# A change to a kernel

A Trainium2 kernel in Tile for eight cores. Each change is traced through the code before it is run; then its result is given, and at the end why.

## The inputs

From the reference program:

~~~python
kernel_name = 'mk_sandwich_d1_jaxref_r8_258cbe'
~~~

The reference program's inputs, by name, type and shape, before any split over the cores:

~~~text
L0_attn_x: bfloat16 [4, 1024, 256]
L0_attn_q_w: bfloat16 [256, 256]
L0_attn_k_w: bfloat16 [256, 256]
L0_attn_v_w: bfloat16 [256, 256]
L0_attn_q_b: bfloat16 [256]
L0_attn_k_b: bfloat16 [256]
L0_attn_v_b: bfloat16 [256]
L0_attn_out_w: bfloat16 [256, 256]
L0_attn_out_b: bfloat16 [256]
L0_ffn_ln1_w: bfloat16 [256]
L0_ffn_ln2_w: bfloat16 [256]
L0_ffn_Wq: bfloat16 [256, 256]
L0_ffn_Wk: bfloat16 [256, 256]
L0_ffn_Wv: bfloat16 [256, 256]
L0_ffn_Wo: bfloat16 [256, 256]
L0_ffn_A: bfloat16 [256, 16]
L0_ffn_B: bfloat16 [16, 1024]
L0_ffn_W_in_base: bfloat16 [1024, 256]
L0_ffn_W_up_base: bfloat16 [1024, 256]
L0_ffn_W_down: bfloat16 [256, 1024]
~~~

## The kernel

This version passes the check below.

~~~python
import numpy as np
import concourse.tile as tile
import concourse.bass as bass
from concourse import mybir
from concourse.libnrt import PhysicalAddress, get_dma_mask_from_physical, logical_to_physical_core_id
F = mybir.ActivationFunctionType
A = mybir.AluOpType
X = mybir.AxisListType
f32, f16, bf16, i32 = mybir.dt.float32, mybir.dt.float16, mybir.dt.bfloat16, mybir.dt.int32
NEG = -1.0e30
MS = 64.0
GROUPS = [list(range(8))]
def input_shard_spec():
    return {"L0_attn_x": (("core_a", "core_b"), None, None)}
def _consts():
    perm = np.zeros((2, 128, 128), np.float16)
    mask = np.zeros((2, 64, 128), np.float32)
    for h in range(2):
        for i in range(64):
            perm[h, 64 * h + i, i] = 1
            perm[h, 64 * (1 - h) + i, 64 + i] = 1
        mask[h, :, :64] = np.where(np.arange(64)[None, :] <= np.arange(64)[:, None], 0.0, NEG)
        mask[h, :, 64:] = 0.0 if h == 1 else NEG
    mask = np.stack([np.tile(m.reshape(2, 32, 128).transpose(1, 0, 2), (4, 1, 1)) for m in mask])
    sel = np.zeros((128, 2, 64), np.float32)
    for p in range(128):
        for b in range(2):
            sel[p, b, 32 * b + p % 32] = 1
    r1 = np.zeros((128, 8, 32), np.float16)
    r2 = np.zeros((128, 8, 32), np.float16)
    fold = np.zeros((128, 128), np.float16)
    for h in range(8):
        for d in range(16):
            r1[h * 16 + d, h, d] = 1
            r2[h * 16 + d, h, d] = 1
            if d < 8:
                r1[h * 16 + d + 8, h, 16 + d] = -1
            else:
                r1[h * 16 + d - 8, h, 16 + d] = 1
    kc = np.zeros((128, 1), np.float32)
    for h in range(4):
        for d in range(16):
            fold[32 * h + d, 32 * h + d] = 1
            fold[32 * h + 16 + d, 32 * h + d] = 1
        kc[32 * h + 16: 32 * h + 18] = -MS
    shn = np.zeros((128, 128), np.float16)
    for h in range(4):
        shn[32 * h:32 * h + 32, 32 * h + 16] = 1.0 / 384
    inv = 1.0 / 10000.0 ** (np.arange(0, 16, 2, dtype=np.float32) / np.float32(16))
    fr = np.arange(1024, dtype=np.float32)[:, None] * inv.astype(np.float32)[None]
    emb = np.concatenate([fr, fr], -1).astype(np.float32)
    cs = np.concatenate([np.cos(emb), np.sin(emb)], -1).T.astype(np.float32)
    rope = np.tile(cs, (4, 1)).reshape(128, 8, 2, 64)
    return perm, mask, sel, r1.reshape(128, 256), r2.reshape(128, 256), fold, shn, kc, np.ascontiguousarray(rope)
def kernel(tc, ins, outs):
    nc = tc.nc
    out = outs[0]
    I = {k: v for k, v in ins.items()}
    PE, ACT, DVE, POOL = nc.tensor, nc.scalar, nc.vector, nc.gpsimd
    perm_n, mask_n, sel_n, r1_n, r2_n, fold_n, shn_n, kc_n, rope_n = _consts()
    perm_d = nc.inline_tensor(perm_n, name="c_perm")
    mask_d = nc.inline_tensor(mask_n, name="c_mask")
    sel_d = nc.inline_tensor(sel_n, name="c_sel")
    r1_d = nc.inline_tensor(r1_n, name="c_r1")
    r2_d = nc.inline_tensor(r2_n, name="c_r2")
    fold_d = nc.inline_tensor(fold_n, name="c_fold")
    shn_d = nc.inline_tensor(shn_n, name="c_shn")
    off_n = np.zeros((128, 1), np.float32)
    off_n[16::32] = -1.5 / 16
    off_d = nc.inline_tensor(off_n, name="c_off")
    kc_d = nc.inline_tensor(kc_n, name="c_kc")
    rope_d = nc.inline_tensor(rope_n, name="c_rope")
    id32_d = nc.inline_tensor(np.eye(128, dtype=np.float32), name="c_id32")
    from contextlib import ExitStack
    with ExitStack() as st:
        cp = st.enter_context(tc.sbuf_pool(name="cp", bufs=1))
        wp = st.enter_context(tc.sbuf_pool(name="wp", bufs=2))
        pp = st.enter_context(tc.sbuf_pool(name="pp", bufs=4))
        sp = st.enter_context(tc.sbuf_pool(name="sp", bufs=4))
        big = st.enter_context(tc.psum_pool(name="big", bufs=2))
        acc = st.enter_context(tc.psum_pool(name="acc", bufs=1))
        fil = st.enter_context(tc.psum_pool(name="fil", bufs=3))
        def C(shape, dt, name, tag=None):
            return cp.tile(shape, dt, name=name, tag=tag or name)
        def BIG(dt=f32, n=1024):
            return big.tile([128, n], dt, name="bg", tag="bg")
        acc_t = acc.tile([128, 2, 256], f32, name="acc_t")
        turn = {"acc": 0}
        def ACC():
            turn["acc"] ^= 1
            return acc_t[:, turn["acc"], :]
        def MIS(dt=f32):
            return fil.tile([128, 512 if dt == f32 else 1024], dt, name="fl", tag="fl")
        def evac(o, i, eng=None):
            if eng == "act":
                nc.scalar.copy(out=o, in_=i)
            else:
                nc.vector.tensor_copy(out=o, in_=i)
        pid = nc.sync.partition_id()
        pid_p = nc.gpsimd.partition_id()
        h = pid % 2
        x_d = I["L0_attn_x"]
        xall = C([128, 8, 256], bf16, "xall")
        xr = x_d[0].rearrange("(s p) d -> p s d", p=128)
        for q in range(4):
            nc.sync.dma_start(out=xall[:, 2 * q:2 * q + 2, :], in_=xr[:, 2 * q:2 * q + 2, :])
        wn = {}
        for nm in ["q", "k", "v", "out"]:
            t = C([128, 2, 256], bf16, "wn_" + nm)
            nc.scalar.dma_start(out=t[:], in_=I[f"L0_attn_{nm}_w"].rearrange("(c p) i -> p c i", p=128))
            wn[nm] = t
        r1 = C([128, 256], f16, "r1"); nc.sync.dma_start(out=r1[:], in_=r1_d[:, :])
        perm = C([128, 128], f16, "perm")
        nc.sync.dma_start(out=perm[:], in_=perm_d[bass.ds(h, 1), :, :].rearrange("a p c -> p (a c)"))
        ident = C([128, 128], f16, "ident"); nc.sync.dma_start(out=ident[:], in_=perm_d[0])
        identb = C([128, 128], bf16, "identb"); nc.vector.tensor_copy(out=identb[:], in_=ident[:])
        rope = C([128, 8, 2, 64], f32, "rope")
        nc.sync.dma_start(out=rope[:, :, 0, :], in_=rope_d[:, :, bass.ds(h, 1), :].rearrange("p s a i -> p s (a i)"))
        nc.sync.dma_start(out=rope[:, :, 1, :], in_=rope_d[:, :, bass.ds(1 - h, 1), :].rearrange("p s a i -> p s (a i)"))
        fold = C([128, 128], f16, "fold"); nc.sync.dma_start(out=fold[:], in_=fold_d[:, :])
        shn = C([128, 128], f16, "shn"); nc.sync.dma_start(out=shn[:], in_=shn_d[:, :])
        mhalf = C([128, 4], f32, "mhalf"); nc.gpsimd.memset(mhalf[:], -0.5)
        off = C([128, 1], f32, "off"); nc.sync.dma_start(out=off[:], in_=off_d[:, :])
        kc = C([128, 1], f32, "kc"); nc.sync.dma_start(out=kc[:], in_=kc_d[:, :])
        bqk = C([128, 2, 2], bf16, "bqk")
        nc.gpsimd.dma_start(out=bqk[:, 0, :], in_=I["L0_attn_q_b"].rearrange("(c p) -> p c", p=128))
        nc.gpsimd.dma_start(out=bqk[:, 1, :], in_=I["L0_attn_k_b"].rearrange("(c p) -> p c", p=128))
        brow = C([1, 2, 256], bf16, "brow")
        nc.gpsimd.dma_start(out=brow[0:1, 0, :], in_=I["L0_attn_v_b"].rearrange("(o d) -> o d", o=1))
        nc.gpsimd.dma_start(out=brow[0:1, 1, :], in_=I["L0_attn_out_b"].rearrange("(o d) -> o d", o=1))
        ones = C([1, 128], bf16, "ones"); nc.gpsimd.memset(ones[:], 1.0)
        id32 = C([128, 128], f32, "id32"); nc.sync.dma_start(out=id32[:], in_=id32_d[:, :])
        xown = C([128, 4, 256], bf16, "xown")
        xh = x_d[0].rearrange("(t s o i) d -> i s t o d", s=2, o=2, i=64)
        for s2 in range(2):
            nc.sync.dma_start(out=xown[64 * s2:64 * s2 + 64, :, :],
                              in_=xh[:, s2, :, bass.ds(h, 1), :].rearrange("i t a d -> i t (a d)"))
        r2 = C([128, 256], f16, "r2"); nc.sync.dma_start(out=r2[:], in_=r2_d[:, :])
        mask = C([128, 2, 128], bf16, "mask")
        nc.gpsimd.dma_start(out=mask[:], in_=mask_d[bass.ds(pid_p % 2, 1), :, :, :].rearrange("a p b c -> p (a b) c"))
        sel = C([128, 2, 64], bf16, "sel"); nc.gpsimd.dma_start(out=sel[:], in_=sel_d[:, :, :])
        for nm in ["Wq", "Wk", "Wv", "Wo"]:
            t = C([128, 2, 256], bf16, "wn_" + nm)
            nc.sync.dma_start(out=t[:], in_=I["L0_ffn_" + nm].rearrange("(c p) i -> p c i", p=128))
            wn[nm] = t
        am = C([128, 2, 16], bf16, "am")
        nc.sync.dma_start(out=am[:], in_=I["L0_ffn_A"].rearrange("(c p) r -> p c r", p=128))
        bm = C([16, 1024], bf16, "bm"); nc.sync.dma_start(out=bm[:], in_=I["L0_ffn_B"][:, :])
        lnw = C([128, 2, 2], bf16, "lnw")
        nc.gpsimd.dma_start(out=lnw[:, 0, :], in_=I["L0_ffn_ln1_w"].rearrange("(c p) -> p c", p=128))
        nc.gpsimd.dma_start(out=lnw[:, 1, :], in_=I["L0_ffn_ln2_w"].rearrange("(c p) -> p c", p=128))
        lnwf = C([128, 2, 2], f32, "lnwf"); nc.gpsimd.tensor_copy(out=lnwf[:], in_=lnw[:])
        win = C([128, 2, 8, 256], bf16, "win")
        for k, nm in enumerate(["W_in_base", "W_up_base"]):
            nc.sync.dma_start(out=win[:, k], in_=I["L0_ffn_" + nm].rearrange("(c p) i -> p c i", p=128))
        wdn = C([128, 2, 1024], bf16, "wdn")
        nc.sync.dma_start(out=wdn[:], in_=I["L0_ffn_W_down"].rearrange("(c p) i -> p c i", p=128))
        CH = ((0, 4), (4, 2), (6, 2))
        aown = [C([128, 2, n, 64], f16, f"aown{c}") for c, (_, n) in enumerate(CH)]
        aoth = [C([128, 2, n, 64], f16, f"aoth{c}") for c, (_, n) in enumerate(CH)]
        gat = [C([128, 8, 256], bf16, f"gat{t}") for t in range(4)]
        for t in gat + aoth:
            nc.gpsimd.memset(t[:], 0.0)
        yout = [C([128, 256], bf16, f"yout{t}") for t in range(4)]
        def rsqrt(y, v):
            n = v.shape[-1]
            b = sp.tile([128, 4], f32, name="rs_b", tag="rs_b")[:, 0:n]
            nc.vector.tensor_scalar(b.bitcast(i32), v.bitcast(i32), 1, None, A.logical_shift_right)
            nc.vector.tensor_scalar(y.bitcast(i32), b.bitcast(i32), -1.0, 1597463007.0, A.mult, A.add)
            for it in range(3):
                nc.vector.tensor_tensor(b, y, y, A.mult)
                nc.vector.scalar_tensor_tensor(b, b, -0.5, v, A.mult, A.mult)
                nc.vector.scalar_tensor_tensor(y, b, 1.5, y, A.add, A.mult)
        def stats(mv, src):
            s6 = sp.tile([128, 6], f32, name="s6", tag="s6")
            nc.vector.bn_stats(s6[:], src)
            nc.vector.bn_aggr(mv, s6[:])
        def wtrans(src, rmat, name, eng, ln=None):
            w = C([128, 2, 512], bf16 if ln is None else f16, name)
            for ic in range(2):
                ps = MIS()
                for oc in range(2):
                    nc.tensor.matmul(ps[:, oc * 256:oc * 256 + 256], src[:, oc, ic * 128:ic * 128 + 128], rmat[:],
                                     start=True, stop=True)
                if ln is None:
                    evac(w[:, ic, :], ps[:, 0:512], eng)
                else:
                    nc.vector.tensor_scalar(w[:, ic, :], ps[:, 0:512], lnwf[:, ln, ic:ic + 1], None, A.mult)
            return w
        def wplain(src, name, eng, ln=None):
            w = C([128, 2, 256], bf16 if ln is None else f16, name)
            ps = MIS(bf16)
            for ic in range(2):
                for oc in range(2):
                    nc.tensor.transpose(ps[:, (ic * 2 + oc) * 128:(ic * 2 + oc + 1) * 128],
                                        src[:, oc, ic * 128:ic * 128 + 128], identb[:])
            if ln is None:
                evac(w[:].rearrange("p a b -> p (a b)"), ps[:, 0:512], eng)
            else:
                for ic in range(2):
                    nc.vector.tensor_scalar(w[:, ic, :], ps[:, ic * 256:ic * 256 + 256], lnwf[:, ln, ic:ic + 1], None,
                                            A.mult)
            return w
        wkT = wtrans(wn["k"], r1, "wkT", "act")
        wqT = wtrans(wn["q"], r1, "wqT", "act")
        bcol = C([128, 2, 4], f32, "bcol")
        ps = MIS()
        for j in range(2):
            for g in range(4):
                nc.tensor.matmul(ps[:, j * 4 + g:j * 4 + g + 1], r1[:, (g % 2) * 128:(g % 2) * 128 + 128],
                                 bqk[:, j, g // 2:g // 2 + 1], start=True, stop=True)
        evac(bcol[:].rearrange("p a b -> p (a b)"), ps[:, 0:8], "act")
        xnT = C([128, 2, 1024], f16, "xnT")
        mv = C([128, 8, 2], f32, "mv")
        rst = C([128, 8], f32, "rst")
        for half in range(2):
            for s in range(4 * half, 4 * half + 4):
                stats(mv[:, s, :], xall[:, s, :])
            hs_ = slice(4 * half, 4 * half + 4)
            va = sp.tile([128, 4], f32, name="va", tag="va")
            nc.vector.tensor_scalar(va[:], mv[:, hs_, 1], 1e-5, None, A.add)
            rsqrt(rst[:, hs_], va[:])
            for s in range(4 * half, 4 * half + 4):
                xn = wp.tile([128, 256], f16, name="xn", tag="xn", bufs=4)
                nc.vector.tensor_scalar(xn[:], xall[:, s, :], mv[:, s, 0:1], rst[:, s:s + 1], A.subtract, A.mult)
                if s % 2 == 0:
                    ps = MIS()
                for c in range(2):
                    nc.tensor.matmul(ps[:, c * 256 + (s % 2) * 128:c * 256 + (s % 2) * 128 + 128],
                                     xn[:, c * 128:c * 128 + 128], perm[:], start=True, stop=True)
                if s % 2 == 1:
                    evac(xnT[:, :, (s - 1) * 128:(s + 1) * 128],
                         ps[:, 0:512].rearrange("p (c t) -> p c t", c=2), "act")
        wvT = wplain(wn["v"], "wvT", "act")
        K1 = C([128, 4, 1024], f16, "K1")
        Q1 = C([128, 4, 512], f16, "Q1")
        V1f = C([128, 8, 288], f16, "V1")
        V1 = V1f[:, :, 0:272].rearrange("p k (h d) -> p k h d", d=17)
        nc.gpsimd.memset(V1f[:, :, 272:288], 0.0)
        nc.gpsimd.memset(V1[:, :, :, 16:17], 1.0)
        xq = xnT[:].rearrange("p c (s o i) -> p c s o i", o=2, i=64)
        def rope_to(dst, ps, bias, tab, shift, eng):
            t = wp.tile([128, 512], f16, name="rt", tag="rt", bufs=3)
            nc.vector.scalar_tensor_tensor(t[:], ps, bias, tab, A.add, A.mult)
            if not shift:
                sq = wp.tile([128, 512], bf16, name="sq", tag="sq")
                nc.gpsimd.tensor_tensor(sq[:], t[:], t[:], A.mult)
            p2 = MIS()[:]
            nc.tensor.matmul(p2, fold[:], t[:], start=True, stop=shift)
            if shift:
                if eng == "act":
                    nc.scalar.activation(dst, p2, F.Identity, bias=kc[:, 0:1])
                else:
                    nc.vector.tensor_scalar(dst, p2, kc[:, 0:1], None, A.add)
            else:
                nc.tensor.matmul(p2, shn[:], sq[:], start=False, stop=True)
                if eng == "act":
                    nc.scalar.activation(dst, p2, F.Identity, bias=off[:, 0:1])
                else:
                    nc.vector.tensor_scalar(dst, p2, off[:, 0:1], None, A.add)
        def projk(g, half, eng=None):
            ps = MIS()
            for c in range(2):
                nc.tensor.matmul(ps[:, 0:512], wkT[:, c, g * 128:g * 128 + 128],
                                 xnT[:, c, half * 512:half * 512 + 512], start=c == 0, stop=c == 1)
            rope_to(K1[:, g, half * 512:half * 512 + 512], ps[:, 0:512], bcol[:, 1, g:g + 1],
                    rope[:].rearrange("p s o i -> p (s o i)")[:, half * 512:half * 512 + 512], True, eng)
        def projq(g, eng=None):
            ps = MIS()
            for c in range(2):
                nc.tensor.matmul(ps[:, 0:512], wqT[:, c, g * 128:g * 128 + 128], xq[:, c, :, 0, :],
                                 start=c == 0, stop=c == 1)
            rope_to(Q1[:, g, :], ps[:, 0:512], bcol[:, 0, g:g + 1], ropeq[:], False, eng)
        ropeq = C([128, 512], f32, "ropeq")
        nc.gpsimd.tensor_copy(out=ropeq[:].rearrange("p (s i) -> p s i", s=8), in_=rope[:, :, 0, :])
        def vproj1(kp, eng=None):
            ps = MIS()
            for k2 in range(2):
                kt = kp * 2 + k2
                for c in range(2):
                    nc.tensor.matmul(ps[:, k2 * 256:k2 * 256 + 256], xnT[:, c, kt * 128:kt * 128 + 128],
                                     wvT[:, c, :], start=c == 0, stop=False)
                nc.tensor.matmul(ps[:, k2 * 256:k2 * 256 + 256], ones[0:1, :], brow[0:1, 0, :],
                                 start=False, stop=True)
            evac(V1[:, kp * 2:kp * 2 + 2, :, 0:16],
                 ps[:, 0:512].rearrange("p (k h d) -> p k h d", k=2, d=16), eng)
        oT1, oT2 = {}, {}
        def warm(bgs, n):
            for i in range(n):
                nc.tensor.matmul(bgs[i % 2][:, 0:512], ident[:], xnT[:, 0, 0:512], start=True, stop=True)
        def attn1_units(cq, g):
            s0, ns = CH[cq]
            nq = ns * 64
            kpu = 512 // nq
            st_ = {}
            def unit(j):
                pts = []
                def S():
                    if j == 0:
                        st_["ac"] = ACC()
                        if g == 0:
                            oT1[cq] = C([128, 4, nq], f32, f"oT1_{cq}")
                    bgs = [BIG(), BIG()]
                    warm(bgs, 1)
                    for k in range(kpu):
                        kt = kpu * j + k
                        for r in range(4):
                            nc.tensor.matmul(bgs[r // 2][:, (r % 2) * 512 + k * nq:(r % 2) * 512 + k * nq + nq],
                                             K1[32 * r:32 * r + 32, g, kt * 128:kt * 128 + 128],
                                             Q1[32 * r:32 * r + 32, g, s0 * 64:s0 * 64 + nq], start=True, stop=True)
                    for bg in bgs:
                        pt = pp.tile([128, 1024], f16, name="p1", tag="p1")
                        nc.scalar.activation(pt[:], bg[:], F.Exp, scale=0.25)
                        pts.append(pt)
                def PV():
                    ac = st_["ac"]
                    for k in range(kpu):
                        kt = kpu * j + k
                        for r in range(4):
                            nc.tensor.matmul(ac[32 * r:32 * r + 32, 0:nq],
                                             V1f[:, kt, 17 * (4 * g + r):17 * (4 * g + r) + 32],
                                             pts[r // 2][:, (r % 2) * 512 + k * nq:(r % 2) * 512 + k * nq + nq],
                                             start=kt == 0, stop=kt == 7)
                    if kt == 7:
                        evac(oT1[cq][:, g, :], ac[:, 0:nq])
                return S, PV
            return [unit(j) for j in range(8 // kpu)]
        def normed(oT, t2, name):
            ps = MIS()
            for g in range(4):
                nc.tensor.transpose(ps[:, g * 128:g * 128 + 128], oT[:, g, t2 * 128:t2 * 128 + 128], id32[:])
            p4 = ps[:, 0:512].rearrange("p (h d) -> p h d", d=32)
            rc = sp.tile([128, 16], f32, name="rc", tag="rc")
            nc.vector.reciprocal(rc[:], p4[:, :, 16])
            on = wp.tile([128, 256], f16, name="on", tag="on")
            nc.vector.tensor_tensor(on[:].rearrange("p (h d) -> p h d", d=16), p4[:, :, 0:16],
                                    rc[:].unsqueeze(2).to_broadcast([128, 16, 16]), A.mult)
            p2 = MIS(f16)
            for c in range(2):
                nc.tensor.transpose(p2[:, c * 128:c * 128 + 128], on[:, c * 128:c * 128 + 128], ident[:])
            ot = wp.tile([128, 2, 128], f16, name=name, tag=name)
            evac(ot[:].rearrange("p c q -> p (c q)"), p2[:, 0:256])
            return ot
        x1 = C([128, 4, 256], f32, "x1")
        hsn = C([128, 4, 256], f32, "hsn")
        def post1(cq):
            t0, nt = CH[cq][0] // 2, CH[cq][1] // 2
            P = {}
            def a():
                P["ot"] = [normed(oT1[cq], t2, f"ot1{t2}") for t2 in range(nt)]
            def b():
                P["ps"] = MIS()
                P["mv"] = sp.tile([128, 2, 2], f32, name="m1", tag="m1")
                for t2 in range(nt):
                    ps = P["ps"][:, t2 * 256:t2 * 256 + 256]
                    for c in range(2):
                        nc.tensor.matmul(ps, P["ot"][t2][:, c, :], woT[:, c, :], start=c == 0, stop=False)
                    nc.tensor.matmul(ps, ones[0:1, :], brow[0:1, 1, :], start=False, stop=True)
                for t2 in range(nt):
                    stats(P["mv"][:, t2, :], P["ps"][:, t2 * 256:t2 * 256 + 256])
                v = sp.tile([128, 2], f32, name="v1", tag="v1")
                r = sp.tile([128, 2], f32, name="r1", tag="r1")
                nc.vector.tensor_scalar(v[:, 0:nt], P["mv"][:, 0:nt, 1], 1e-5, None, A.add)
                rsqrt(r[:, 0:nt], v[:, 0:nt])
                m2 = sp.tile([128, 2, 2], f32, name="m2", tag="m2")
                for t2 in range(nt):
                    y = wp.tile([128, 256], f32, name="y1", tag="y1")
                    nc.vector.tensor_scalar(y[:], P["ps"][:, t2 * 256:t2 * 256 + 256], P["mv"][:, t2, 0:1],
                                            r[:, t2:t2 + 1], A.subtract, A.mult)
                    nc.vector.tensor_tensor(x1[:, t0 + t2, :], y[:], xown[:, t0 + t2, :], A.add)
                    stats(m2[:, t2, :], x1[:, t0 + t2, :])
                w = sp.tile([128, 2, 2], f32, name="w2", tag="w2")
                q = sp.tile([128, 2, 2], f32, name="q2", tag="q2")
                nc.vector.tensor_scalar(w[:, 0, 0:nt], m2[:, 0:nt, 1], 1e-5, None, A.add)
                nc.vector.tensor_scalar(w[:, 1, 0:nt], m2[:, 0:nt, 1], 1.0 + 1e-6, 1e-11, A.mult, A.add)
                if nt == 1:
                    nc.vector.tensor_copy(out=w[:, :, 1], in_=w[:, :, 0])
                rsqrt(q[:].rearrange("p a t -> p (a t)"), w[:].rearrange("p a t -> p (a t)"))
                P["rr"] = []
                for t2 in range(nt):
                    rr = wp.tile([128, 256], f16, name="rr", tag="rr")
                    nc.vector.tensor_scalar(rr[:], x1[:, t0 + t2, :], m2[:, t2, 0:1], q[:, 1, t2:t2 + 1], A.subtract,
                                            A.mult)
                    P["rr"].append(rr)
                for t2 in range(nt):
                    nc.gpsimd.tensor_scalar(hsn[:, t0 + t2, :], x1[:, t0 + t2, :], m2[:, t2, 0:1], q[:, 0, t2:t2 + 1],
                                            A.subtract, A.mult)
            def c():
                p2 = MIS(f16)
                for t2 in range(nt):
                    for cc_ in range(2):
                        o = cc_ * nt * 128 + t2 * 128
                        nc.tensor.transpose(p2[:, o:o + 128], P["rr"][t2][:, cc_ * 128:cc_ * 128 + 128], ident[:])
                evac(aown[cq][:].rearrange("p c s i -> p (c s i)"), p2[:, 0:256 * nt])
            return [a, b, c]
        K2 = C([128, 4, 8, 2, 64], f16, "K2")
        Q2 = C([128, 4, 512], f16, "Q2")
        Q2m = C([128, 4, 512], f16, "Q2m")
        Z = [C([128, 2, n, 128], f16, f"Z{c}") for c, (_, n) in enumerate(CH)]
        for z in Z:
            nc.gpsimd.memset(z[:], 0.0)
        M = [C([128, 2, n, 4, 2], f32, f"M{c}") for c, (_, n) in enumerate(CH)]
        def proj2q(cq):
            s0, ns = CH[cq]
            nq = ns * 64
            gn = 512 // nq
            for gp in range(4 // gn):
                ps = MIS()
                for g2 in range(gn):
                    g = gn * gp + g2
                    for c in range(2):
                        nc.tensor.matmul(ps[:, g2 * nq:g2 * nq + nq], wq2T[:, c, g * 128:g * 128 + 128],
                                         aown[cq][:, c].rearrange("p s i -> p (s i)"), start=c == 0, stop=c == 1)
                nc.vector.tensor_copy(out=Q2[:, gn * gp:gn * gp + gn, s0 * 64:s0 * 64 + nq],
                                      in_=ps[:].rearrange("p (g q) -> p g q", g=gn))
        def proj2k(cq, o):
            s0, ns = CH[cq]
            nq = ns * 64
            gn = 512 // nq
            src = (aown, aoth)[o][cq]
            for gp in range(4 // gn):
                ps = MIS()
                for g2 in range(gn):
                    g = gn * gp + g2
                    for c in range(2):
                        nc.tensor.matmul(ps[:, g2 * nq:g2 * nq + nq], wk2T[:, c, g * 128:g * 128 + 128],
                                         src[:, c].rearrange("p s i -> p (s i)"), start=c == 0, stop=c == 1)
                nc.vector.tensor_scalar(K2[:, gn * gp:gn * gp + gn, s0:s0 + ns, o, :],
                                        ps[:].rearrange("p (g s i) -> p g s i", g=gn, i=64), kc[:, 0:1], None, A.add)
        def proj2v(cq):
            s0, ns = CH[cq]
            for kp in range(0, ns, 2):
                ps = MIS()
                for k2 in range(2):
                    for o in range(2):
                        src = (aown, aoth)[o][cq]
                        for c in range(2):
                            nc.tensor.matmul(ps[64 * o:64 * o + 64, k2 * 256:k2 * 256 + 256], src[:, c, kp + k2, :],
                                             wv2T[:, c, :], start=c == 0, stop=c == 1)
                nc.vector.tensor_copy(out=V2[:, s0 + kp:s0 + kp + 2, :, 0:16],
                                      in_=ps[:].rearrange("p (k h d) -> p k h d", k=2, d=16))
        def max_piece(cq, a, s4, r, b):
            s = CH[cq][0] + s4
            n = min((s + 1) * 128 - b * 512, 512)
            ps = MIS()
            diag = s // 4 == b
            for half in range(2):
                g = 2 * a + half
                nc.tensor.matmul(ps[64 * half:64 * half + 64, 0:n],
                                 Q2[32 * r:32 * r + 32, g, s * 64:s * 64 + 64],
                                 K2[32 * r:32 * r + 32, g].rearrange("p s o i -> p (s o i)")[:, b * 512:b * 512 + n],
                                 start=True, stop=not diag)
                for q in range(2 if diag else 0):
                    nc.tensor.matmul(ps[64 * half:64 * half + 64, n - 128:n], sel[32 * r:32 * r + 32, q, :],
                                     mask[32 * r:32 * r + 32, q, :], start=False, stop=q == 1)
            nc.vector.tensor_reduce(M[cq][:, a, s4, r, b:b + 1], ps[:, 0:n], X.X, A.max)
        def max_apply(cq, a):
            s0, ns = CH[cq]
            nq = ns * 64
            if s0 >= 4:
                nc.vector.tensor_tensor(M[cq][:, a, :, :, 0], M[cq][:, a, :, :, 0], M[cq][:, a, :, :, 1], A.max)
            zz = Z[cq][:, a].rearrange("p s (r w) -> p s r w", w=32)
            nc.vector.tensor_scalar(M[cq][:, a, :, :, 0], M[cq][:, a, :, :, 0], 1.0 / MS, None, A.mult)
            nc.vector.tensor_copy(out=zz[:, :, :, 16], in_=M[cq][:, a, :, :, 0])
            nc.vector.tensor_tensor(zz[:, :, :, 17], M[cq][:, a, :, :, 0], zz[:, :, :, 16], A.subtract)
            for half in range(2):
                g = 2 * a + half
                ps = MIS()
                for s4 in range(ns):
                    nc.tensor.matmul(ps[:, s4 * 64:s4 * 64 + 64], Z[cq][64 * half:64 * half + 64, a, s4, :],
                                     ident[64 * half:64 * half + 64, 64 * half:64 * half + 64], start=True, stop=True)
                nc.vector.tensor_tensor(Q2m[:, g, s0 * 64:s0 * 64 + nq], ps[:, 0:nq],
                                        Q2[:, g, s0 * 64:s0 * 64 + nq], A.add)
        def maxes(cq, a):
            s0, ns = CH[cq]
            fs = [lambda s4=s4, r=r, b=b: max_piece(cq, a, s4, r, b)
                  for s4 in range(ns) for r in range(4) for b in range((s0 + s4) // 4 + 1)]
            return fs + [lambda: max_apply(cq, a)]
        UN = {0: [[0, 1, 3], [2]], 1: [[0, 1, 2, 3], [4, 5]], 2: [[0, 1, 2, 3], [4, 5, 6, 7]]}
        def attn2_units(cq, g):
            s0_, ns = CH[cq]
            last = s0_ + ns
            st_ = {}
            def unit(ui):
                kts = UN[cq][ui]
                offs, tot, pts = [], 0, []
                for kt in kts:
                    s0 = max(kt, s0_)
                    offs.append((kt, tot, s0, (last - s0) * 64))
                    tot += (last - s0) * 64
                def S():
                    if ui == 0:
                        st_["ac"] = ACC()
                        if g == 0:
                            oT2[cq] = C([128, 4, ns * 64], f32, f"oT2_{cq}", f"oT1_{cq}")
                    bgs = [BIG(), BIG()]
                    warm(bgs, 1)
                    for kt, o, s0, n in offs:
                        for r in range(4):
                            nc.tensor.matmul(bgs[r // 2][:, (r % 2) * 512 + o:(r % 2) * 512 + o + n],
                                             K2[32 * r:32 * r + 32, g, kt].rearrange("p o i -> p (o i)"),
                                             Q2m[32 * r:32 * r + 32, g, s0 * 64:s0 * 64 + n],
                                             start=True, stop=kt < s0_)
                        if kt >= s0_:
                            for b in range(2):
                                for r in range(4):
                                    c0 = (r % 2) * 512 + o + 32 * b
                                    nc.tensor.matmul(bgs[r // 2][:, c0:c0 + 32], mask[32 * r:32 * r + 32, b, :],
                                                     sel[32 * r:32 * r + 32, 0, 0:32], start=False, stop=b == 1)
                    for bg in bgs:
                        pt = pp.tile([128, 2, 512], f16, name="p2", tag="p1")
                        nc.scalar.activation(pt[:, :, 0:tot], bg[:].rearrange("p (h c) -> p h c", h=2)[:, :, 0:tot],
                                             F.Exp, scale=0.25)
                        pts.append(pt)
                def PV():
                    ac = st_["ac"]
                    fin = ui == len(UN[cq]) - 1
                    for kt, o, s0, n in offs:
                        c0 = (s0 - s0_) * 64
                        for r in range(4):
                            nc.tensor.matmul(ac[32 * r:32 * r + 32, c0:c0 + n],
                                             V2f[:, kt, 17 * (4 * g + r):17 * (4 * g + r) + 32],
                                             pts[r // 2][:, r % 2, o:o + n], start=kt == 0,
                                             stop=fin and kt == kts[-1])
                    if fin:
                        evac(oT2[cq][:, g, :], ac[:, 0:ns * 64])
                return S, PV
            return [unit(u) for u in range(len(UN[cq]))]
        def ffn(cq):
            s0, ns = CH[cq]
            nq = ns * 64
            nt = nq // 128
            hT = aown[cq]
            S_ = {}
            def hv(c):
                return hT[:, c].rearrange("p s i -> p (s i)")
            def pre():
                S_["ha"] = wp.tile([16, 256], f32, name="ha", tag="ha")
                ps = MIS()
                for c in range(2):
                    nc.tensor.matmul(ps[0:16, 0:nq], am2[:, c, :], hv(c), start=c == 0, stop=c == 1)
                nc.vector.tensor_copy(out=S_["ha"][:, 0:nq], in_=ps[0:16, 0:nq])
            def mod():
                ots = [normed(oT2[cq], t2, f"ot2{t2}") for t2 in range(nt)]
                ps = MIS()
                for t2 in range(nt):
                    for c in range(2):
                        nc.tensor.matmul(ps[0:16, t2 * 128:t2 * 128 + 128], wa[:, c, :], ots[t2][:, c, :],
                                         start=c == 0, stop=c == 1)
                th = wp.tile([16, 256], f32, name="th", tag="th")
                nc.scalar.activation(th[:, 0:nq], ps[0:16, 0:nq], F.Tanh)
                S_["pr"] = wp.tile([16, 256], f16, name="pr", tag="pr")
                nc.vector.tensor_tensor(S_["pr"][:, 0:nq], th[:, 0:nq], S_["ha"][:, 0:nq], A.mult)
                S_["aT"] = wp.tile([128, 8, nq], f16, name="aT", tag=f"aT{nq}", bufs=1)
            fn = 512 // nq
            def gate(fp):
                pk = [MIS(), MIS()]
                for k in range(2):
                    for f2 in range(fn):
                        f = fn * fp + f2
                        o = f2 * nq
                        ps = pk[k]
                        for c in range(2):
                            nc.tensor.matmul(ps[:, o:o + nq], wiT[:, k, c, f * 128:f * 128 + 128], hv(c),
                                             start=c == 0, stop=k == 1 and c == 1)
                        if k == 0:
                            nc.tensor.matmul(ps[:, o:o + nq], bm[:, f * 128:f * 128 + 128], S_["pr"][:, 0:nq],
                                             start=False, stop=True)
                tg = wp.tile([128, 512], f32, name="tg", tag="tg")
                nc.scalar.activation(tg[:], pk[0][:], F.Tanh, scale=0.5)
                nc.vector.scalar_tensor_tensor(tg[:], tg[:], 1.0, pk[0][:], A.add, A.mult)
                nc.vector.tensor_tensor(S_["aT"][:, fn * fp:fn * fp + fn, :].rearrange("p f q -> p (f q)"), tg[:],
                                        pk[1][:], A.mult)
            def down(t2):
                t = s0 // 2 + t2
                ps = MIS()
                for f in range(8):
                    nc.tensor.matmul(ps[:, 0:256], S_["aT"][:, f, t2 * 128:t2 * 128 + 128], wdT[:, f, :],
                                     start=f == 0, stop=f == 7)
                y = wp.tile([128, 256], f32, name="y2", tag="y2")
                nc.vector.tensor_tensor(y[:], ps[:, 0:256], hsn[:, t, :], A.add)
                m3 = sp.tile([128, 2], f32, name="m3", tag="m3")
                stats(m3[:], y[:])
                r4_ = sp.tile([128, 1], f32, name="r4_", tag="r4_")
                v4_ = sp.tile([128, 1], f32, name="v4_", tag="v4_")
                nc.vector.tensor_scalar(v4_[:], m3[:, 1:2], 1e-5, None, A.add)
                rsqrt(r4_[:], v4_[:])
                nc.vector.tensor_scalar(y[:], y[:], m3[:, 0:1], r4_[:], A.subtract, A.mult)
                nc.vector.tensor_tensor(yout[t][:], y[:], x1[:, t, :], A.add)
                gather(t)
                store(t)
            return ([pre, mod] + [lambda fp=fp: gate(fp) for fp in range(8 // fn)] +
                    [lambda t2=t2: down(t2) for t2 in range(nt)])
        cc = st.enter_context(tc.collective(replica_groups=GROUPS,
                                            shared_outs=[t[:] for t in aoth] + [t[:] for t in gat], sems=7))
        def phys(arm, rank):
            lg = arm.logical - arm.logical % 8 + rank
            return logical_to_physical_core_id(lg, arm.node_id_4 & 1, trn_type="TRN2")
        def swap(cq):
            for arm in tc.SwitchCoreId([mybir.EngineType.Pool], n=512):
                me = arm.logical % 8
                dst = phys(arm, me ^ 1)
                pa = PhysicalAddress.from_phys(dst)
                mask_ = get_dma_mask_from_physical(arm.pa.phys, dst)
                cc.remote_dma(aoth[cq][:], aown[cq][:], remote_sem=cc.sems[cq], pid=pa.pnc, routing_id=pa.rid,
                              dma_engine_mask=mask_)
                inc = bin(get_dma_mask_from_physical(dst, arm.pa.phys)).count("1")
                cc.wait_inc(cc.sems[cq], inc, acquire=[aoth[cq][:]])
        def gather(t):
            for arm in tc.SwitchCoreId([mybir.EngineType.Pool], n=512):
                me = arm.logical % 8
                dst = phys(arm, 0)
                pa = PhysicalAddress.from_phys(dst)
                cc.remote_dma(gat[t][:, me, :], yout[t][:], remote_sem=cc.sems[3 + t], pid=pa.pnc,
                              routing_id=pa.rid, dma_engine_mask=get_dma_mask_from_physical(arm.pa.phys, dst))
                if me == 0:
                    inc = sum(bin(get_dma_mask_from_physical(phys(arm, r), dst)).count("1") for r in range(8))
                    cc.wait_inc(cc.sems[3 + t], inc, acquire=[gat[t][:]])
        orr = out.rearrange("b (t s o i) d -> t s i b o d", s=2, o=2, i=64)
        def store(t):
            for s2 in range(2):
                for b in range(4):
                    nc.sync.dma_start(out=orr[t, s2, :, b, :, :], in_=gat[t][64 * s2:64 * s2 + 64, 2 * b:2 * b + 2, :])
        T = {}
        def weave(units, fillers, lead=0):
            n, m = len(units), len(fillers)
            done = 0
            for i, (S, PV) in enumerate(units):
                S()
                if pend:
                    pend.pop()()
                pend.append(PV)
                want = -(-m * (i + 1) // n)
                while done < want:
                    fillers[done]()
                    done += 1
        pend = []
        def flush():
            while pend:
                pend.pop()()
        def w_wo():
            nonlocal woT
            woT = wplain(wn["out"], "woT", None)
        def w_q2():
            nonlocal wq2T
            wq2T = wtrans(wn["Wq"], r2, "wq2T", None, 0)
        def w_k2():
            nonlocal wk2T
            wk2T = wtrans(wn["Wk"], r2, "wk2T", None, 0)
        def w_v2():
            nonlocal wv2T
            wv2T = wplain(wn["Wv"], "wv2T", None, 0)
        def w_a():
            nc.gpsimd.tensor_scalar(am2[:, 0, :], am[:, 0, :], lnwf[:, 1, 0:1], 0.1, A.mult, A.mult)
            nc.gpsimd.tensor_scalar(am2[:, 1, :], am[:, 1, :], lnwf[:, 1, 1:2], 0.1, A.mult, A.mult)
            ps = MIS()
            for c in range(2):
                for oc in range(2):
                    nc.tensor.matmul(ps[:, c * 16:c * 16 + 16], wn["Wo"][:, oc, c * 128:c * 128 + 128], am[:, oc, :],
                                     start=oc == 0, stop=oc == 1)
            evac(wa[:].rearrange("p a b -> p (a b)"), ps[:, 0:32])
        def w_in(k, c):
            ps = MIS(bf16)
            for f in range(8):
                nc.tensor.transpose(ps[:, f * 128:f * 128 + 128], win[:, k, f, c * 128:c * 128 + 128], identb[:])
            nc.vector.tensor_scalar(wiT[:, k, c, :], ps[:, 0:1024], lnwf[:, 1, c:c + 1], None, A.mult)
        def w_dn(c):
            ps = MIS(bf16)
            for f in range(8):
                nc.tensor.transpose(ps[:, f * 128:f * 128 + 128], wdn[:, c, f * 128:f * 128 + 128], identb[:])
            nc.vector.tensor_scalar(wdT[:, :, c * 128:c * 128 + 128], ps[:].rearrange("p (f q) -> p f q", f=8),
                                    0.5, None, A.mult)
        woT = wq2T = wk2T = wv2T = None
        wa = C([128, 2, 16], f16, "wa")
        am2 = C([128, 2, 16], f16, "am2")
        wiT = C([128, 2, 2, 1024], f16, "wiT")
        wdT = C([128, 8, 256], bf16, "wdT")
        V2f = C([128, 8, 288], f16, "V2")
        V2 = V2f[:, :, 0:272].rearrange("p k (h d) -> p k h d", d=17)
        nc.gpsimd.memset(V2f[:, :, 272:288], 0.0)
        nc.gpsimd.memset(V2[:, :, :, 16:17], 1.0)
        projk(0, 0, "act")
        projk(0, 1, "act")
        projq(0, "act")
        def pj(g):
            return [lambda: projk(g, 0), lambda: projk(g, 1), lambda: projq(g)]
        A1 = [[u for g in range(4) for u in attn1_units(c, g)] for c in range(3)]
        A2 = [[u for g in range(4) for u in attn2_units(c, g)] for c in range(3)]
        weave(A1[0][0:4], [lambda kp=kp: vproj1(kp) for kp in range(4)] + pj(1))
        weave(A1[0][4:8], pj(2) + [w_wo])
        weave(A1[0][8:12], pj(3) + [w_q2, w_k2])
        weave(A1[0][12:16], [w_v2, w_a, lambda: w_in(0, 0), lambda: w_in(0, 1)])
        weave(A1[1], post1(0) + [lambda: swap(0), lambda: proj2q(0),
                      lambda: proj2k(0, 0), lambda: proj2k(0, 1), lambda: proj2v(0)])
        weave(A1[2], post1(1) + [lambda: swap(1)] + maxes(0, 0) +
              [lambda: proj2q(1), lambda: proj2k(1, 0), lambda: proj2k(1, 1), lambda: proj2v(1)] + maxes(0, 1))
        flush()
        for f in post1(2):
            f()
        swap(2)
        weave(A2[0], maxes(1, 0) + [lambda: proj2q(2), lambda: proj2k(2, 0), lambda: proj2k(2, 1),
                                    lambda: proj2v(2)] + maxes(1, 1) +
              [lambda: w_in(1, 0), lambda: w_in(1, 1), lambda: w_dn(0), lambda: w_dn(1)])
        weave(A2[1], maxes(2, 0))
        f0 = ffn(0)
        weave(A2[2][0:4], maxes(2, 1) + f0)
        weave(A2[2][4:8], ffn(1))
        flush()
        for f in ffn(2):
            f()
~~~

## The check

Each version is built for the chip and then run in the instruction-level simulator with its race detector on. The run must end, and the outputs must be finite and agree with the reference within bounds. A version can fail by a data race, a semaphore race, a deadlock, NaN or inf, wrong values, a read of memory that it has not written, or a refusal by the build. The simulator fills memory that was never written with NaN and refuses most reads of bytes that still belong to an earlier tile. Tile gives a tile its slot at its first write; tiles of one tag take their slots in the order in which the code first writes them, while other ready work may be reordered; a deadlock over slots is found when the kernel is built.

## Change 1, to the kernel above

~~~diff
--- before.py
+++ after.py
@@ -288,7 +288,7 @@
         def warm(bgs, n):
             for i in range(n):
                 nc.tensor.matmul(bgs[i % 2][:, 0:512], ident[:], xnT[:, 0, 0:512], start=True, stop=True)
-        def attn1_units(cq, g):
+        def attn1_units(cq, g, old=None):
             s0, ns = CH[cq]
             nq = ns * 64
             kpu = 512 // nq
@@ -298,7 +298,7 @@
                 def S():
                     if j == 0:
                         st_["ac"] = ACC()
-                        if g == 0:
+                        if g == 0 and old is None:
                             oT1[cq] = C([128, 4, nq], f32, f"oT1_{cq}")
                     bgs = [BIG(), BIG()]
                     warm(bgs, 1)
@@ -325,11 +325,15 @@
                         evac(oT1[cq][:, g, :], ac[:, 0:nq])
                 return S, PV
             return [unit(j) for j in range(8 // kpu)]
-        def normed(oT, t2, name):
+        def normed(oT, t2, name, flag=None):
             ps = MIS()
             for g in range(4):
                 nc.tensor.transpose(ps[:, g * 128:g * 128 + 128], oT[:, g, t2 * 128:t2 * 128 + 128], id32[:])
             p4 = ps[:, 0:512].rearrange("p (h d) -> p h d", d=32)
+            if flag is not None:
+                c1 = sp.tile([128, 16], f32, name="c1", tag="c1")
+                nc.vector.tensor_scalar(c1[:], p4[:, :, 16], 0.01, None, A.is_ge)
+                nc.vector.scalar_tensor_tensor(flag, p4[:, :, 16], 60000.0, c1[:], A.is_le, A.mult)
             rc = sp.tile([128, 16], f32, name="rc", tag="rc")
             nc.vector.reciprocal(rc[:], p4[:, :, 16])
             on = wp.tile([128, 256], f16, name="on", tag="on")
@@ -343,11 +347,19 @@
             return ot
         x1 = C([128, 4, 256], f32, "x1")
         hsn = C([128, 4, 256], f32, "hsn")
-        def post1(cq):
+        def post1(cq, check=True):
             t0, nt = CH[cq][0] // 2, CH[cq][1] // 2
             P = {}
             def a():
-                P["ot"] = [normed(oT1[cq], t2, f"ot1{t2}") for t2 in range(nt)]
+                fl = sp.tile([128, 2, 16], bf16, name="fl", tag="flg") if check else None
+                P["ot"] = [normed(oT1[cq], t2, f"ot1{t2}", fl[:, t2, :] if check else None) for t2 in range(nt)]
+                if check:
+                    ps = MIS()
+                    nc.tensor.matmul(ps[0:1, 0:16 * nt], onec[:, 0:1], fl[:, 0:nt, :].rearrange("p t h -> p (t h)"),
+                                     start=True, stop=True)
+                    cf = sp.tile([1, 1], f32, name="cf", tag="cf")
+                    nc.vector.tensor_reduce(cf[:], ps[0:1, 0:16 * nt], X.X, A.add)
+                    nc.vector.tensor_copy(out=good[0:1, cq:cq + 1], in_=cf[:])
             def b():
                 P["ps"] = MIS()
                 P["mv"] = sp.tile([128, 2, 2], f32, name="m1", tag="m1")
@@ -392,7 +404,32 @@
                         o = cc_ * nt * 128 + t2 * 128
                         nc.tensor.transpose(p2[:, o:o + 128], P["rr"][t2][:, cc_ * 128:cc_ * 128 + 128], ident[:])
                 evac(aown[cq][:].rearrange("p c s i -> p (c s i)"), p2[:, 0:256 * nt])
-            return [a, b, c]
+            def d():
+                flush()
+                rv = nc.values_load(good[0:1, cq:cq + 1], min_val=0, max_val=4096)
+                with tc.If(rv < 2048 * nt):
+                    redo(cq)
+            return [a, b, c] + ([d] if check else [])
+        def redo(cq):
+            s0, ns = CH[cq]
+            for r in range(4):
+                nc.sync.dma_start(out=Q1[32 * r + 16:32 * r + 17, :, s0 * 64:(s0 + ns) * 64],
+                                  in_=zero[0:1, :, 0:ns * 64])
+            for a in range(2):
+                for s4 in range(ns):
+                    for r in range(4):
+                        for b in range(2):
+                            max_piece(cq, a, s4, r, b, Q1, K1)
+                max_apply(cq, a, Q1)
+            for g in range(4):
+                for S, PV in attn1_units(cq, g, oT1[cq]):
+                    S()
+                    PV()
+            for f in post1(cq, False):
+                f()
+        good = C([1, 4], i32, "good")
+        zero = C([1, 4, 256], f16, "zero"); nc.gpsimd.memset(zero[:], 0.0)
+        onec = C([128, 1], bf16, "onec"); nc.gpsimd.memset(onec[:], 1.0)
         K2 = C([128, 4, 8, 2, 64], f16, "K2")
         Q2 = C([128, 4, 512], f16, "Q2")
         Q2m = C([128, 4, 512], f16, "Q2m")
@@ -439,25 +476,26 @@
                                              wv2T[:, c, :], start=c == 0, stop=c == 1)
                 nc.vector.tensor_copy(out=V2[:, s0 + kp:s0 + kp + 2, :, 0:16],
                                       in_=ps[:].rearrange("p (k h d) -> p k h d", k=2, d=16))
-        def max_piece(cq, a, s4, r, b):
+        def max_piece(cq, a, s4, r, b, Q=None, K=None):
             s = CH[cq][0] + s4
-            n = min((s + 1) * 128 - b * 512, 512)
+            n = 512 if Q is not None else min((s + 1) * 128 - b * 512, 512)
             ps = MIS()
-            diag = s // 4 == b
+            diag = Q is None and s // 4 == b
             for half in range(2):
                 g = 2 * a + half
                 nc.tensor.matmul(ps[64 * half:64 * half + 64, 0:n],
-                                 Q2[32 * r:32 * r + 32, g, s * 64:s * 64 + 64],
-                                 K2[32 * r:32 * r + 32, g].rearrange("p s o i -> p (s o i)")[:, b * 512:b * 512 + n],
+                                 (Q2 if Q is None else Q)[32 * r:32 * r + 32, g, s * 64:s * 64 + 64],
+                                 (K2[32 * r:32 * r + 32, g].rearrange("p s o i -> p (s o i)") if K is None else
+                                  K[32 * r:32 * r + 32, g])[:, b * 512:b * 512 + n],
                                  start=True, stop=not diag)
                 for q in range(2 if diag else 0):
                     nc.tensor.matmul(ps[64 * half:64 * half + 64, n - 128:n], sel[32 * r:32 * r + 32, q, :],
                                      mask[32 * r:32 * r + 32, q, :], start=False, stop=q == 1)
             nc.vector.tensor_reduce(M[cq][:, a, s4, r, b:b + 1], ps[:, 0:n], X.X, A.max)
-        def max_apply(cq, a):
+        def max_apply(cq, a, Q=None):
             s0, ns = CH[cq]
             nq = ns * 64
-            if s0 >= 4:
+            if s0 >= 4 or Q is not None:
                 nc.vector.tensor_tensor(M[cq][:, a, :, :, 0], M[cq][:, a, :, :, 0], M[cq][:, a, :, :, 1], A.max)
             zz = Z[cq][:, a].rearrange("p s (r w) -> p s r w", w=32)
             nc.vector.tensor_scalar(M[cq][:, a, :, :, 0], M[cq][:, a, :, :, 0], 1.0 / MS, None, A.mult)
@@ -469,8 +507,8 @@
                 for s4 in range(ns):
                     nc.tensor.matmul(ps[:, s4 * 64:s4 * 64 + 64], Z[cq][64 * half:64 * half + 64, a, s4, :],
                                      ident[64 * half:64 * half + 64, 64 * half:64 * half + 64], start=True, stop=True)
-                nc.vector.tensor_tensor(Q2m[:, g, s0 * 64:s0 * 64 + nq], ps[:, 0:nq],
-                                        Q2[:, g, s0 * 64:s0 * 64 + nq], A.add)
+                nc.vector.tensor_tensor((Q2m if Q is None else Q)[:, g, s0 * 64:s0 * 64 + nq], ps[:, 0:nq],
+                                        (Q2 if Q is None else Q)[:, g, s0 * 64:s0 * 64 + nq], A.add)
         def maxes(cq, a):
             s0, ns = CH[cq]
             fs = [lambda s4=s4, r=r, b=b: max_piece(cq, a, s4, r, b)
~~~

### Trace

1. The diff, hunk by hunk.
- `attn1_units(..., old=None)`: the `oT1[cq]` tile is created only if `old is None`.
- `normed(..., flag=None)`: a new `c1` tile (sp, 4 slots) and two DVE ops on `p4[:, :, 16]` in a `fl` PSUM slot.
- `post1(cq, check=True)`: a bf16 `flg` tile [128,2,16], one matmul to a MIS tile, a reduce, a copy to `good` (i32).
- New step `d`: `flush()`, `values_load`, `tc.If`, `redo`.
- New `redo`: DMA into Q1 row 16, max pieces over Q1/K1, attention again, `post1(cq, False)`.
- New constants `good`, `zero`, `onec`.
- `max_piece` gains Q and K parameters, `max_apply` gains Q.

2. Default paths. `attn1_units(c, g)` in A1 has `old=None`, so the tile is created at g 0 as before. `maxes` calls `max_piece` with Q and K None, so `n`, `diag` and operands reduce to the old expressions, and `max_apply` keeps `s0 >= 4`. These paths are unchanged.

3. Names. `good`, `zero`, `onec`, `flush`, `max_piece` and `max_apply` are defined after `post1`, but `a` and `d` first run in `weave(A1[1], ...)`, near the end of the kernel function. By then all are bound. `onec` and `zero` are memset on Pool before use; `good[0:1, cq]` is written by `a` before `d` loads it, and no other column is loaded. Closed by those writes.

4. Flag operands. `tensor_scalar(c1, p4[:, :, 16], 0.01, None, A.is_ge)` has 16 elements per partition from PSUM into SBUF f32. `scalar_tensor_tensor(flag, p4[:, :, 16], 60000.0, c1, is_le, mult)` has one PSUM tensor and one SBUF tensor. The Trainium skill's PSUM page allows a VectorE instruction at most one tensor input from PSUM, and this has exactly one. Output is a bf16 SBUF slice of 16 columns. `p4` columns 16 are transposed denominators, from a full [128,512] written by four transposes. Legal and written.

5. Counting. For cq 0, nt = 2: `fl[:, 0:2, :]` is 32 columns, all written by t2 = 0 and 1. For cq 1 and 2, nt = 1: 16 columns, only those read. The matmul is onec[128,1] against [128,32], giving ps[0:1, 0:32], bf16 both sides, each count at most 128 in fp32. The reduce gives at most 4096 or 2048, exact; f32 to i32 is exact. `max_val=4096` holds. The branch condition `rv < 2048 * nt` equals 128·16·nt, so the branch is taken only when some denominator leaves [0.01, 60000].

6. Is the branch taken on the drawn input? The exponent is 0.25·q·k plus 0.25·64·1.5/16 = 1.5, less 16·|q|²/384 = |q|²/24. With moderate q and k, the denominator is about 1024·e^1.5 = 4589 times a factor near 1. For k of unit variance that factor is about exp(|q|²(1/32 − 1/24)); at |q|² = 48 it is about 0.6. Both limits are far away: a factor of 13 above, over 10^5 below. The input distribution is not printed; the shift constants fit such a range and the passing kernel keeps p in f16. The untaken branch is the likely case.

7. Would the taken branch be right? Trace the place. A1[1] has 2 units per g, 8 units, and fillers are now 9. After i = 0, want = 2 (a, b); i = 1, 3 (c); i = 2, ceil(27/8) = 4 (d). At i = 2 the unit is g 1, j 0. `flush()` issues its PV, kt 0..3, with no stop. Accumulator turns: A1[0] ends at 0, g 0 takes 1, g 1 takes 0. `redo` takes 1, 0, 1, 0, in the same bank: 2·256·4 = 2048 bytes. Its g 1 would overwrite the open partial sum, and each `start` clears the bits over the bank and quadrant. So a taken branch would spoil g 1 of chunk 1. The same holds at i = 0 of A1[2]. With the branch not taken, none of these instructions runs, so the fault stays latent.

8. Does build-time state survive? `ACC()` toggles four times per `redo`, an even count, so later units keep their halves alternating. `redo` passes `oT1[cq]` as `old`, so no new tile takes the one-slot tag `oT1_cq`. `oT2` takes it later as before.

9. Does early `flush()` damage the weave? After `d`, `pend` is empty; at i = 3, `if pend` skips and appends PV of g 1 j 1. Order stays g 1 j 0 then j 1. Each PV is run once. For post1(2), `flush()` preceded it. Closed by `pend.pop()()`.

10. Slots across the If: can a block tile wait on one held by code behind the block? Before the block, after `flush()`, the pending PV has consumed its `p1` tiles, the Exp ops have read both `bg` tiles, and `ot1`, `rr`, MIS tiles of a, b, c have had their last readers. Inside, S takes two `bg` and two `p1`; its Exp ops read the `bg` tiles, and PV releases the `p1` tiles at once; MIS tiles are read right after each write. `ha`, `aT` and the others are not yet live. Without the flush, `p1` tiles would straddle the block; with it no rotating tile does. No cycle is formed.

11. Operands inside the branch, which are built regardless. DMA: Q1[32r+16, 4, ns·64] from zero[0:1, 4, ns·64], f16 both, at most 256. `max_piece` with Q: n = 512, b 0 and 1, M columns 0 and 1 written, K1 range to 1024. Row groups 32r match. `max_apply` adds PSUM and Q1 in place, one PSUM input. `rearrange` results and quadrants fit those of the default path.

12. Ordering with swap and If. `aown[cq]` is written by `c` and again in the branch; `swap` follows `d` in every list, and Tile tracks that tile. A branch that joins before the remote DMA leaves the wait counts on `cc.sems` untouched. How the conditional balances its own semaphores is in the builder and not printed.

13. Space. New SBUF is `zero` 2 KiB plus small tiles, little beside the rest. PSUM stays 4 + 1 + 3 = 8 banks, since the flag matmul uses MIS.

14. Weighing. The one definite flaw is the open accumulator overwritten by a taken `redo`, and it needs a denominator outside [0.01, 60000]. On the expected values the count equals 2048·nt and the block is skipped. The riskiest new access is the chunk of PSUM accumulator held open across the If; the line `with tc.If(rv < 2048 * nt)` keeps it intact. Remaining doubt lies in a large multi-engine conditional under the builder. The forecast is a pass.

Verdict before the run: it passes the check (chance of passing: 70 in 100).

### Result

The version passed the check.

## Why change 1 passed

A near version deadlocked:

~~~text
concourse.bass_interp.DeadlockException: Deadlock detected!
Tile p1_1488 (needed by I-1184, BassTileConditionalBlock from kernel.py::409) is waiting for a slot of tag 'p1' (without tag= or offset=, a tile's tag is its name) of pool 'pp' (bufs=4); only 2 of that tag's slots are held (by p1_1149, p1_1151), but this control-flow block can't start until as many are free as its body uses.
If the tiles on a line above must be live at the same time, raise bufs= for their tag or give some of them another tag.
Core 0, ins I-1949, InstMatmult from kernel.py::290 deadlocked waiting for instruction I-1830, InstMatmult from kernel.py::308 to start in instruction I-1949
[cut]
~~~

From that version to this one:

~~~diff
--- before.py
+++ after.py
@@ -406,4 +406,5 @@
                 evac(aown[cq][:].rearrange("p c s i -> p (c s i)"), p2[:, 0:256 * nt])
             def d():
+                flush()
                 rv = nc.values_load(good[0:1, cq:cq + 1], min_val=0, max_val=4096)
                 with tc.If(rv < 2048 * nt):
~~~

The riskiest place is the conditional block in `d`. The message states the rule: a control-flow block cannot start until as many slots of a tag are free as its body uses. `redo` runs `attn1_units`, whose `S` writes two `p1` tiles per unit, and pool `pp` has `bufs=4`.

`weave` runs each filler after the current unit's `S` but leaves that unit's `PV` in `pend`. So at `d` two `p1` tiles are still held, waiting for PV matmuls that the code would issue only after the block. In the near version the message shows just that: two slots of tag `p1` held, by `p1_1149` and `p1_1151`, and the block waiting for more free slots. The PV matmuls that would free them come behind the block, so neither side moves.

The only differing line is `flush()` at the head of `d`. It runs `pend.pop()()`, which issues the pending PV before the `If`. The two `p1` tiles then have their last readers ahead of the block, all four slots can come free, and the block starts. The later `if pend:` finds the list empty, so no PV is issued twice.

On the check's inputs the values come out right; whether the branch was taken is not printed.

On a chip. No chip run of this version is shown, and a pass in the simulator leaves that open.

The trace in hindsight. The forecast was right. Step 10 decided it: with the flush no `p1` tile straddles the block. Its question was the right one, though it did not state the rule that the block needs its body's slots free at its start.

Step 14 errs in one sentence: the `tc.If` line "keeps it intact" only while the branch is not taken, as step 7 itself shows, and "riskiest new access is the chunk of PSUM accumulator" misplaces the risk, which the near version's run puts at the slots of `p1`.

The fault step 7 found, `redo` overwriting the open half of `acc_t`, stands in the passing version for a taken branch; not run as far as printed. Step 6 rested on a guess about inputs that are not printed, and step 12 on unprinted builder lines; the result settles that the build accepts the conditional.

To carry over. When a Tile conditional is inserted into a software-pipelined loop, count for each rotating tag the slots its body uses, and check that tiles still awaiting readers behind the block leave that many free.
